# A change to a kernel

A Trainium2 kernel in raw Bass. Each change is traced through the code before it is run; then its result is given, and at the end why.

## The inputs

From the reference program:

~~~python
kernel_name = 'mk_macaron_d2_jaxref_r8_2c658b'
~~~

The reference program's inputs, by name, type and shape:

~~~text
L0_attn_x: float32 [8, 512, 128]
L0_attn_ln_gamma: float32 [128]
L0_attn_ln_beta: float32 [128]
L0_attn_in_proj_w: float32 [128, 512]
L0_attn_conv_w: float32 [256, 4]
L0_attn_conv_b: float32 [256]
L0_attn_x_proj_w: float32 [256, 40]
L0_attn_dt_proj_w: float32 [8, 256]
L0_attn_dt_proj_b: float32 [256]
L0_attn_A_log: float32 [256, 16]
L0_attn_D: float32 [256]
L0_attn_out_proj_w: float32 [256, 128]
L0_attn_glu_w: float32 [128, 256]
L0_attn_glu_b: float32 [256]
L0_ffn_W_gate: float32 [128, 8]
L0_ffn_W1: float32 [8, 128, 512]
L0_ffn_b1: float32 [8, 512]
L0_ffn_W2: float32 [8, 512, 128]
L0_ffn_b2: float32 [8, 128]
L1_attn_Wqkv: float32 [384, 128]
L1_attn_bqkv: float32 [384]
L1_attn_Wout: float32 [128, 128]
L1_attn_bout: float32 [128]
L1_ffn_w1s: float32 [128, 512]
L1_ffn_w2s: float32 [128, 512]
L1_ffn_w3s: float32 [512, 128]
L1_ffn_W1: float32 [8, 128, 512]
L1_ffn_W2: float32 [8, 128, 512]
L1_ffn_W3: float32 [8, 512, 128]
L1_ffn_Wg: float32 [128, 8]
~~~

## The kernel

This version passes the check below. Parts that the changes do not touch are left out, as marked.

~~~python
from contextlib import ExitStack
import numpy as np
import concourse.bass as bass
from concourse import mybir
F32 = mybir.dt.float32
F32R = mybir.dt.float32r
ALU = mybir.AluOpType
ACT = mybir.ActivationFunctionType
AX = mybir.AxisListType
NSEQ, SEQ, D = 8, 512, 128
P = 128
NT = SEQ // P
EPS = 1e-5
E = 8
HID = 512
HC = HID // P
INNER, NST, RANK, TAPS = 256, 16, 8, 4
NH = INNER // P
# ... lines 19 to 50 left out
def ln_tiles(sb, tag=""):
# ... lines 52 to 62 left out
def root(eng, T, eps):
    return eng.activation(T["sd"][:], T["mv"][:, :, 1], ACT.Sqrt, bias=eps[:, 0:1])
def normed(eng, T, dst, src):
    for k in range(NT):
        x = eng.tensor_scalar(dst[:, k, :], src[:, k, :], T["mv"][:, k, 0:1], T["rs"][:, k:k + 1], ALU.subtract, ALU.mult)
    return x
def transposes(eng, out, src, ident):
    for k in range(NT):
        x = eng.transpose(out[:, k * P:(k + 1) * P], src[:, k, :], ident[:])
    return x
def three(eng, out, ahi, alo, bhi, blo):
    eng.matmul(out, ahi, bhi, start=True, stop=False)
    eng.matmul(out, ahi, blo, start=False, stop=False)
    return eng.matmul(out, alo, bhi, start=False, stop=True)
def consts(nc, S, sb):
    C = dict(ident=sb("ident", [P, P]), eps=sb("eps", [P, 1]), one=sb("one", [P, 1]), pow2=sb("pow2", [P, E]))
    zeroed = S.count("ident_zeroed")
    def pool(eng):
        eng.memset(C["ident"][:], 0.0).then_inc(zeroed.sem)
        eng.wait_ge(zeroed.sem, zeroed.at(0))
        eng.affine_select(out=C["ident"][:], in_=C["ident"][:], compare_op=ALU.not_equal, fill=1.0,
                          base=0, pattern=[[-1, P]], channel_multiplier=1)
        eng.memset(C["one"][:], 1.0)
        eng.memset(C["eps"][:], EPS)
        for e in range(E):
            eng.memset(C["pow2"][:, e:e + 1], float(1 << (E - 1 - e)))
    with nc.Block() as block:
        block.gpsimd(pool)
    return C
def ffn0_weights(a):
    return dict(up=lambda e: a["L0_ffn_W1"][e], down=lambda e: a["L0_ffn_W2"][e].rearrange("(c p) d -> p c d", p=P),
                gate=a["L0_ffn_W_gate"], b1=a["L0_ffn_b1"].rearrange("e (c p) -> (e c) p", p=P), b2=a["L0_ffn_b2"])
class Bank:
    def __init__(self, psum):
        self.psum, self.free = psum, None
    def wait(self, eng):
        if self.free is not None:
            eng.wait_ge(*self.free)
class Side:
    def __init__(self, eng, pieces, places, back=-1):
        self.eng, self.pieces, self.places, self.back, self.begun = eng, pieces, places, back, {}
    def step(self, v):
        s, j = divmod(v, E * HC)
        s -= self.back
        if 0 <= s < NSEQ:
            if s not in self.begun:
                self.begun[s] = self.pieces(self.eng, s)
            for _ in range(self.places.count(j)):
                next(self.begun[s], None)
def weave(*parts):
    slot, live = min(first for first, _ in parts), list(parts)
    while live:
        for part in list(live):
            if slot >= part[0] and next(part[1], "end") == "end":
                live.remove(part)
        slot += 1
def ffn0_up(nc, S, sb, w, raw):
    W = dict(up_hi=sb("up_hi", [P, E, HID], F32R), up_lo=sb("up_lo", [P, E, HID], F32R), dn=sb("dn", [P, E, HC, D]), wg=sb("wg", [P, E]),
             b1=sb("b1", [P, E, HC]), b1_rows=sb("b1_rows", [E * HC, P]), b2=sb("b2", [E, D]))
    W["small"] = S.dma("f0_small_loaded", 1, ("wg", "b1", "b2"))
    W["raw_ld"] = [S.dma(f"f0_raw{r}_loaded", 2) for r in range(4)]
    W["dn_ld"] = [S.dma(f"f0_down{e}_loaded") for e in range(E)]
    W["split"] = S.count("f0_weights_split", E, ("hi", "lo"))
    W["b1_T"], W["b1_at"] = S.count("f0_b1_turned"), S.count("f0_b1_ready")
    split, raw_ld = W["split"], W["raw_ld"]
    def sync_small(eng):
        eng.dma_start(W["wg"][:], w["gate"]).then_inc(W["small"].sem, 16)
        eng.dma_start(W["b1_rows"][:], w["b1"]).then_inc(W["small"].sem, 16)
        eng.dma_start(W["b2"][:], w["b2"]).then_inc(W["small"].sem, 16)
    def sync_experts(eng):
        for e in range(E):
            if e >= 4:
                eng.wait_ge(split.sem, split.at(e - 4, "lo"))
            eng.dma_start(raw[e % 4][:], w["up"](e)).then_inc(raw_ld[e % 4].sem, 16)
            eng.dma_start(W["dn"][:, e, :, :], w["down"](e)).then_inc(W["dn_ld"][e].sem, 16)
    def pool(eng):
        for e in range(E):
            eng.wait_ge(raw_ld[e % 4].sem, raw_ld[e % 4].at(e // 4))
            eng.tensor_copy(W["up_hi"][:, e, :], raw[e % 4][:]).then_inc(split.sem)
            eng.wait_ge(split.sem, split.at(e, "hi"))
# ... lines 143 to 149 stand in the diff
    xn, xT = sb("xn" + tag, [P, NT, D]), sb("xT" + tag, [P, SEQ])
    xT_hi = [sb(f"xT_hi{p}" + tag, [P, SEQ], F32R) for p in range(2)]
    xT_lo = [sb(f"xT_lo{p}" + tag, [P, SEQ], F32R) for p in range(2)]
    lg, top = sb("lg" + tag, [P, NT, E]), sb("top" + tag, [P, NT, 8])
    sel, ex, den = sb("sel" + tag, [P, NT, E]), sb("ex" + tag, [P, NT, E]), sb("den" + tag, [P, NT])
    mk = [sb(f"mk{p}" + tag, [P, NT, E]) for p in range(2)]
    mkT = sb("mkT" + tag, [E, SEQ])
    hf = [sb(f"hf{r}" + tag, [P, SEQ]) for r in range(NR)]
    n = "f0" + tag
    pd = S.count(n + "_prep_dve", NSEQ, ("stats", "mv", "rs", "out", "lo", "lg", "top", "sel", "sub", "pick", "sum", "rec", "mk"))
    pa = S.count(n + "_prep_act", NSEQ, ("sd", "xT", "hi", "exp"))
    pp = S.count(n + "_prep_pe", NSEQ, ("T", "gate"))
    up_done, relu, y_done = S.count(n + "_up_done", END), S.count(n + "_relu_done", END), S.count(n + "_down_done", END)
# ... lines 163 to 169 stand in the diff
        XB.wait(eng)
        transposes(eng, XB.psum, xn, C["ident"]).then_inc(pp.sem)
        XB.free = (pd.sem, pd.at(s, "lo"))
        yield
        eng.wait_ge(pa.sem, pa.at(s, "xT"))
        if s == 0:
            eng.wait_ge(W["small"].sem, W["small"].at(0, "b2"))
        XB.wait(eng)
        for k in range(NT):
            x = eng.matmul(XB.psum[:, k * E:(k + 1) * E], xT[:, k * P:(k + 1) * P], W["wg"][:], start=True, stop=True)
        x.then_inc(pp.sem)
        XB.free = (pd.sem, pd.at(s, "lg"))
        yield
    def prep_act(eng, s):
        q = s % 2
        eng.wait_ge(pd.sem, pd.at(s, "mv"))
        root(eng, T, C["eps"]).then_inc(pa.sem)
        yield
        if s >= 1:
            eng.wait_ge(pp.sem, pp.at(s - 1, "gate"))
        eng.wait_ge(pp.sem, pp.at(s, "T"))
        eng.copy(xT[:], XB.psum[:]).then_inc(pa.sem)
        yield
        if s >= 2:
            eng.wait_ge(up_done.sem, up_done.at((s - 1) * NJ - 1))
        eng.copy(xT_hi[q][:], XB.psum[:]).then_inc(pa.sem)
        yield
        eng.wait_ge(pd.sem, pd.at(s, "sub"))
        eng.activation(ex[:], lg[:], ACT.Exp).then_inc(pa.sem)
        yield
    def prep_dve(eng, s):
        q = s % 2
        eng.wait_ge(*x_ready(s))
        bn_stats(eng, T, x_at(s)).then_inc(pd.sem)
        yield
        eng.wait_ge(pd.sem, pd.at(s, "stats"))
        bn_mean(eng, T).then_inc(pd.sem)
        yield
        eng.wait_ge(pa.sem, pa.at(s, "sd"))
        eng.reciprocal(T["rs"][:], T["sd"][:]).then_inc(pd.sem)
        yield
        if s >= 1:
            eng.wait_ge(pp.sem, pp.at(s - 1, "T"))
        eng.wait_ge(pd.sem, pd.at(s, "rs"))
        normed(eng, T, xn, x_at(s)).then_inc(pd.sem)
        yield
        eng.wait_ge(pa.sem, pa.at(s, "hi"))
        eng.tensor_tensor(xT_lo[q][:], XB.psum[:], xT_hi[q][:].bitcast(F32), ALU.subtract).then_inc(pd.sem)
        yield
        eng.wait_ge(pp.sem, pp.at(s, "gate"))
        eng.tensor_copy(lg[:], XB.psum[:, 0:NT * E].rearrange("p (k e) -> p k e", e=E)).then_inc(pd.sem)
        yield
        eng.wait_ge(pd.sem, pd.at(s, "lg"))
        eng.memset(T["tick"][:], 0.0)
        for k in range(NT):
            x = eng.max(top[:, k, :], lg[:, k, :])
        x.then_inc(pd.sem)
        yield
        second, first = top[:, :, 1:2].to_broadcast([P, NT, E]), top[:, :, 0:1].to_broadcast([P, NT, E])
        eng.wait_ge(pd.sem, pd.at(s, "top"))
        eng.tensor_tensor(sel[:], lg[:], second, ALU.is_ge).then_inc(pd.sem)
        yield
        eng.wait_ge(pd.sem, pd.at(s, "sel"))
        eng.tensor_tensor(lg[:], lg[:], first, ALU.subtract).then_inc(pd.sem)
        yield
        eng.wait_ge(pa.sem, pa.at(s, "exp"))
        eng.tensor_tensor(ex[:], ex[:], sel[:], ALU.mult).then_inc(pd.sem)
        yield
        eng.wait_ge(pd.sem, pd.at(s, "pick"))
        eng.reduce_sum(den[:], ex[:], AX.X).then_inc(pd.sem)
        yield
        eng.wait_ge(pd.sem, pd.at(s, "sum"))
        eng.reciprocal(den[:], den[:]).then_inc(pd.sem)
        yield
        eng.wait_ge(pd.sem, pd.at(s, "rec"))
        eng.scalar_tensor_tensor(mk[q][:], ex[:], 0.5 / E, den[:, :, None].to_broadcast([P, NT, E]), ALU.mult, ALU.mult).then_inc(pd.sem)
        yield
    def pe(eng):
        side = Side(eng, prep_pe, PREP_PE)
        for v in SLOTS:
            if 0 <= v < END:
                s, j = divmod(v, NJ)
                e, c = divmod(j, HC)
                H, h, q = HB[hbank(v)], slice(c * P, (c + 1) * P), s % 2
                if j == 0:
                    eng.wait_ge(pd.sem, pd.at(s, "lo"))
                if s == 0 and c == 0:
                    eng.wait_ge(W["split"].sem, W["split"].at(e, "lo"))
                H.wait(eng)
                three(eng, H.psum[:], W["up_hi"][:, e, h], W["up_lo"][:, e, h], xT_hi[q][:], xT_lo[q][:]).then_inc(up_done.sem)
                H.free = (relu.sem, relu.at(v))
            if LEAD <= v < END + LEAD:
                J = v - LEAD
                s, j = divmod(J, NJ)
                e, c = divmod(j, HC)
                Y, r = YB[ybank(J // HC)], J % NR
                if s == 0 and c == 0:
                    eng.wait_ge(W["dn_ld"][e].sem, W["dn_ld"][e].at(0))
                if c == 0:
                    Y.wait(eng)
                eng.wait_ge(relu.sem, relu.at(J))
                for k in range(NT):
                    t = slice(k * P, (k + 1) * P)
                    x = eng.matmul(Y.psum[:, t], hf[r][:, t], W["dn"][:, e, c, :], start=c == 0 and k == 0, stop=c == HC - 1 and k == NT - 1, skip_group_check=True)
                x.then_inc(y_done.sem)
                if c == HC - 1:
                    Y.free = (acc_done.sem, acc_done.at(J // HC))
            s, j = divmod(v, NJ)
            if 0 <= s < NSEQ and j == 2:
                eng.wait_ge(pd.sem, pd.at(s, "mk"))
                XB.wait(eng)
                for k in range(NT):
                    x = eng.transpose(XB.psum[0:E, k * P:(k + 1) * P], mk[s % 2][:, k, :], C["ident"][:])
                x.then_inc(bias_p.sem)
                XB.free = (bias_a.sem, bias_a.at(s))
            if 0 <= s < NSEQ and j == 4:
                XB.wait(eng)
                for k in range(NT):
                    x = eng.matmul(XB.psum[:, k * P:(k + 1) * P], mkT[:, k * P:(k + 1) * P], W["b2"][:], start=True, stop=True)
                x.then_inc(bias_p.sem)
                XB.free = (bias_d.sem, bias_d.at(s))
            side.step(v)
            yield
    def act(eng):
        side = Side(eng, prep_act, PREP_ACT)
        for v in SLOTS:
            s, j = divmod(v, NJ)
            if 0 <= v < END:
                e, c = divmod(j, HC)
                if v == 0:
                    eng.wait_ge(W["b1_at"].sem, W["b1_at"].at(0))
                if v >= NR:
                    eng.wait_ge(y_done.sem, y_done.at(v - NR))
                eng.wait_ge(up_done.sem, up_done.at(v))
                eng.activation(hf[v % NR][:], HB[hbank(v)].psum[:], ACT.Relu, bias=W["b1"][:, e, c:c + 1]).then_inc(relu.sem)
                if j == 3:
                    if s >= 1:
                        eng.wait_ge(bias_p.sem, bias_p.at(s - 1, "mm"))
                    eng.wait_ge(bias_p.sem, bias_p.at(s, "T"))
                    eng.copy(mkT[:], XB.psum[0:E, :]).then_inc(bias_a.sem)
            side.step(v)
            yield
# ... lines 312 to 318 stand in the diff
                q = s % 2
                if c == HC - 1:
                    eng.wait_ge(y_done.sem, y_done.at(J))
                    if e == 0:
                        eng.wait_ge(pd.sem, pd.at(s, "mk"))
                        eng.wait_ge(*acc_ready(s))
                    elif e == 1:
                        eng.wait_ge(bias_d.sem, bias_d.at(s))
                    else:
                        eng.wait_ge(acc_done.sem, acc_done.at(s * E + e - 1))
                    Y = YB[ybank(J // HC)].psum
                    for k in range(NT):
                        x = eng.scalar_tensor_tensor(acc[q][:, k, :], Y[:, k * P:(k + 1) * P], mk[q][:, k, e:e + 1], acc[q][:, k, :], ALU.mult, ALU.add)
                    x.then_inc(acc_done.sem)
                if j == HC:
                    eng.wait_ge(bias_p.sem, bias_p.at(s, "mm"))
                    eng.wait_ge(acc_done.sem, acc_done.at(s * E))
                    eng.tensor_tensor(acc[q][:], acc[q][:], XB.psum[:].rearrange("p (k d) -> p k d", d=D), ALU.add).then_inc(bias_d.sem)
            side.step(v)
            yield
    def x_read(s):
        return pd.sem, pd.at(s, "out")
    def done(s):
        return acc_done.sem, acc_done.at(s * E + E - 1)
    return dict(pe=pe, act=act, dve=dve, x_read=x_read, done=done, slots=SLOTS)
def mamba(S, C, sb, a, x_at, x_ready, o, o_free, rows_dram, da, da_free, PD, PH, XM):
    NJ, RA, RP, RB = NST * NH, 4, 3, 3
    END, LAG = NSEQ * NJ, 2
    XW = RANK + 2 * NST
    def two(name, shape):
        return [sb(name + str(p) + "_m", shape) for p in range(2)]
    T = ln_tiles(sb, "_m")
    w_in, w_x = sb("w_in", [P, 2 * INNER]), sb("w_x", [P, NH, XW])
    w_dt2, w_out = sb("w_dt2", [RANK, INNER]), sb("w_out", [P, NH, D])
    w_glu, b_glu, ones = sb("w_glu", [P, 2 * D]), sb("b_glu", [1, 2 * D]), sb("ones", [1, P], F32R)
    ones_f, b_hi, b_lo = sb("ones_f", [1, P]), sb("b_hi", [1, 2 * D], F32R), sb("b_lo", [1, 2 * D], F32R)
    rows, cols = sb("rows", [8, P]), sb("cols", [P, 8])
    a_neg, conv_w, cv = sb("a_neg", [P, NH, NST]), sb("conv_w", [P, NH, TAPS]), [sb(f"cv{h}", [P, SEQ]) for h in range(NH)]
    tap = sb("tap", [P, SEQ])
    xn, xm, skip = sb("xn_m", [P, NT, D]), sb("xm_m", [P, NT, D]), two("skip", [P, NT, D])
    hT, xi = sb("hT", [P, SEQ]), sb("xi", [P, NH, TAPS - 1 + SEQ])
    u, sz = two("u", [P, NH, SEQ]), two("sz", [P, NH, SEQ])
    xdb = sb("xdb", [XW, SEQ])
    dt, du = two("dt", [P, NH, SEQ]), two("du", [P, NH, SEQ])
    ph = [sb(f"ph{r}", [P, SEQ]) for r in range(RP)]
    bt = [sb(f"bt{r}", [P, SEQ]) for r in range(RB)]
    ct = [sb(f"ct{r}", [P, SEQ]) for r in range(RB)]
    y = two("y", [P, NH, SEQ])
    gT, sg = sb("gT", [P, SEQ]), sb("sg", [P, NT, D])
    GAM, BET, CB, DV, DB = 0, 1, 2, 4, 6
    vec_ld, mat_ld = S.dma("m_vectors_loaded", 5), S.dma("m_weights_loaded", 8)
    zeroed = S.count("m_zeroed", 1, ("ones", "one_r", "xi", "b_hi", "b_lo"))
    rows_T, a_exp = S.count("m_rows_turned"), S.count("m_a_exp")
    ready = S.count("m_consts_ready", 1, ("cols", "a"))
    pd = S.count("m_prep_dve", NSEQ, ("stats", "mv", "rs", "out", "skip", "stats2", "mv2", "rs2", "out2", "h", "sp0", "du0", "sp1", "du1"))
    pa = S.count("m_prep_act", NSEQ, ("sd", "sd2", "e0", "e1", "e2", "e3", "u0", "u1", "x", "v0", "a0", "x0", "v1", "a1", "x1", "l0", "l1"))
    pp = S.count("m_prep_pe", NSEQ, ("T", "in0", "in1", "in2", "in3", "x", "dt0", "dt1"))
    pm = S.count("m_prep_tap", NSEQ, ("m01", "m11", "m02", "m12", "m03", "m13"))
    pc = S.count("m_prep_pool", NSEQ, ("t00", "t10", "t01", "t11", "t02", "t12", "t03", "t13"))
    kept = S.dma("m_rows_kept", NSEQ)
    b_ld, c_ld = [S.dma(f"m_b{r}_spread", END) for r in range(RB)], [S.dma(f"m_c{r}_spread", END) for r in range(RB)]
    da_done, db_done = S.count("m_decay_done", END), S.count("m_db_done", END)
    hs_done, ph_done, ys_done = S.count("m_scan_done", END), S.count("m_ph_done", END), S.count("m_ysum_done", NSEQ * (NJ - NH))
    td = S.count("m_tail_dve", NSEQ, ("yd0", "yd1", "y20", "y21", "go0", "go1", "fin"))
    tp, ta = S.count("m_tail_pe", NSEQ, ("op", "gl0", "gl1")), S.count("m_tail_act", NSEQ, ("gT", "sg0", "sg1"))
    PREP_PE = (14, 16, 17, 18, 19, 25, 27, 28)
    PREP_ACT = (10, 12, 17, 18, 19, 20, 24, 24, 26, 28, 28, 28, 29, 29, 29, 29, 29)
    PREP_DVE = (9, 9, 11, 11, 11, 11, 11, 13, 13, 15, 30, 30, 30, 30)
    PREP_POOL = (19, 19, 20, 20, 21, 21, 22, 22)
    TAIL_PE, TAIL_ACT, TAIL_DVE = (3, 5, 7), (4, 6, 8), (1, 1, 2, 2, 6, 8, 8)
    SLOTS = range(-NJ, END + 10)
    def row(ap):
        return ap.rearrange("(h p) -> h p", p=P)
    def sync_weights(eng):
        eng.dma_start(rows[GAM:GAM + 1, :], row(a["L0_attn_ln_gamma"])).then_inc(vec_ld.sem, 16)
        eng.dma_start(rows[BET:BET + 1, :], row(a["L0_attn_ln_beta"])).then_inc(vec_ld.sem, 16)
        eng.dma_start(rows[CB:CB + 2, :], row(a["L0_attn_conv_b"])).then_inc(vec_ld.sem, 16)
        eng.dma_start(rows[DV:DV + 2, :], row(a["L0_attn_D"])).then_inc(vec_ld.sem, 16)
        eng.dma_start(rows[DB:DB + 2, :], row(a["L0_attn_dt_proj_b"])).then_inc(vec_ld.sem, 16)
        eng.dma_start(w_in[:], a["L0_attn_in_proj_w"]).then_inc(mat_ld.sem, 16)
# ... lines 399 to 407 left out
    def sync(eng):
        for v in SLOTS:
            s, j = divmod(v, NJ)
# ... lines 411 to 414 left out
            if v % NH == 0 and 0 <= N < END // NH:
# ... lines 416 to 421 left out
            if v % NH == 1 and 0 <= N < END // NH:
# ... lines 423 to 426 left out
    def pool(eng):
# ... lines 428 to 436 left out
        for v in SLOTS:
            if 0 <= v - LAG < END and (v - LAG) % NJ >= NH:
# ... lines 439 to 455 left out
    def prep_pe(eng, s):
# ... lines 457 to 459 left out
        transposes(eng, XM.psum, xm, C["ident"]).then_inc(pp.sem)
# ... lines 461 to 481 left out
    def prep_act(eng, s):
        q = s % 2
        eng.wait_ge(pd.sem, pd.at(s, "mv"))
        root(eng, T, C["eps"]).then_inc(pa.sem)
        yield
        eng.wait_ge(pd.sem, pd.at(s, "mv2"))
        root(eng, T, C["eps"]).then_inc(pa.sem)
# ... lines 489 to 514 left out
        for h in range(NH):
            if s >= 2 and h == 0:
                eng.wait_ge(db_done.sem, db_done.at((s - 1) * NJ - 1))
# ... lines 518 to 526 left out
        for h in range(NH):
            eng.wait_ge(pa.sem, pa.at(s, f"x{h}"))
            eng.activation(du[q][:, h, :], du[q][:, h, :], ACT.Ln, bias=C["one"][:, 0:1]).then_inc(pa.sem)
            yield
    def prep_dve(eng, s):
        q = s % 2
        eng.wait_ge(*x_ready(s))
        bn_stats(eng, T, x_at(s)).then_inc(pd.sem)
# ... lines 535 to 542 left out
        normed(eng, T, xn, x_at(s)).then_inc(pd.sem)
        yield
        eng.wait_ge(pd.sem, pd.at(s, "out"))
        eng.tensor_tensor(skip[q][:], x_at(s)[:], xn[:], ALU.add).then_inc(pd.sem)
# ... lines 547 to 592 left out
    G = XM.psum[:].rearrange("p (k c) -> p k c", k=2)
    def tail_act(eng, s):
# ... lines 595 to 599 left out
        for i in range(2):
# ... lines 601 to 603 left out
            eng.activation(sg[:, 2 * i:2 * i + 2, :], G[:, :, D:2 * D], ACT.Sigmoid).then_inc(ta.sem)
            yield
    def tail_dve(eng, s):
        q = s % 2
        for h in range(NH):
            eng.wait_ge(*summed(s * NJ + NJ - NH + h))
# ... lines 610 to 615 left out
        for i in range(2):
# ... lines 617 to 619 left out
            eng.tensor_tensor(o[q][:, 2 * i:2 * i + 2, :], G[:, :, 0:D], sg[:, 2 * i:2 * i + 2, :], ALU.mult).then_inc(td.sem)
# ... lines 621 to 624 left out
    def decay(eng, J):
        s, j = divmod(J, NJ)
# ... lines 627 to 632 left out
        eng.activation(da[J % RA][:], dt[s % 2][:, j % NH, :], ACT.Exp, scale=a_neg[:, j % NH, j // NH:j // NH + 1]).then_inc(da_done.sem)
    def times_b(eng, J):
        s, j = divmod(J, NJ)
        N = J // NH
        if j == 0:
            eng.wait_ge(pd.sem, pd.at(s, "du1"))
        if J >= 1:
            eng.wait_ge(hs_done.sem, hs_done.at(J - 1))
        eng.wait_ge(b_ld[N % RB].sem, b_ld[N % RB].at(N // RB))
        eng.tensor_tensor(PD[:], du[s % 2][:, j % NH, :], bt[N % RB][:], ALU.mult).then_inc(db_done.sem)
    def scan(eng, J):
        eng.wait_ge(da_done.sem, da_done.at(J))
        eng.wait_ge(db_done.sem, db_done.at(J))
        if J >= 1:
            eng.wait_ge(ph_done.sem, ph_done.at(J - 1))
        eng.tensor_tensor_scan(PH[:], da[J % RA][:], PD[:], 0.0, ALU.mult, ALU.add).then_inc(hs_done.sem)
    def times_c(eng, J):
        s, j = divmod(J, NJ)
        N, n, h = J // NH, j // NH, j % NH
        eng.wait_ge(hs_done.sem, hs_done.at(J))
        eng.wait_ge(c_ld[N % RB].sem, c_ld[N % RB].at(N // RB))
        if n == 0:
            if s >= 2 and h == 0:
                eng.wait_ge(tp.sem, tp.at(s - 2, "op"))
            out = y[s % 2][:, h, :]
        else:
            if J >= RP and (J - RP) % NJ >= NH:
                eng.wait_ge(*summed(J - RP))
            out = ph[J % RP][:]
        eng.tensor_tensor(out, PH[:], ct[N % RB][:], ALU.mult).then_inc(ph_done.sem)
    def summed(J):
        s, j = divmod(J, NJ)
        return ys_done.sem, ys_done.at(s * (NJ - NH) + j - NH)
    def ysum(eng, J):
        s, j = divmod(J, NJ)
        eng.wait_ge(ph_done.sem, ph_done.at(J))
        if j >= 2 * NH:
            eng.wait_ge(*summed(J - NH))
        eng.tensor_tensor(y[s % 2][:, j % NH, :], y[s % 2][:, j % NH, :], ph[J % RP][:], ALU.add).then_inc(ys_done.sem)
    def pe(eng):
        side, late = Side(eng, prep_pe, PREP_PE), Side(eng, tail_pe, TAIL_PE, 1)
        for v in SLOTS:
            if v == -NJ:
                eng.wait_ge(vec_ld.sem, vec_ld.at(4))
                eng.transpose(XM.psum[:, 0:8], rows[0:8, :], C["ident"][0:8, 0:8]).then_inc(rows_T.sem)
                XM.free = (ready.sem, ready.at(0, "cols"))
            late.step(v)
            side.step(v)
            yield
    def act(eng):
        side, late = Side(eng, prep_act, PREP_ACT), Side(eng, tail_act, TAIL_ACT, 1)
        for v in SLOTS:
            if v == -NJ:
                eng.wait_ge(mat_ld.sem, mat_ld.at(7))
                eng.activation(a_neg[:], a_neg[:], ACT.Exp).then_inc(a_exp.sem)
            if 0 <= v + 1 < END:
                decay(eng, v + 1)
            late.step(v)
            side.step(v)
            yield
    def dve(eng):
        side, late = Side(eng, prep_dve, PREP_DVE), Side(eng, tail_dve, TAIL_DVE, 1)
        for v in SLOTS:
            if v == -NJ:
                eng.wait_ge(rows_T.sem, rows_T.at(0))
                eng.tensor_copy(cols[:], XM.psum[:, 0:8]).then_inc(ready.sem)
                eng.wait_ge(a_exp.sem, a_exp.at(0))
                eng.tensor_scalar(a_neg[:], a_neg[:], -1.0, None, ALU.mult).then_inc(ready.sem)
            if 0 <= v < END:
                scan(eng, v)
            if 0 <= v + 1 < END:
                times_b(eng, v + 1)
            if 0 <= v < END:
                times_c(eng, v)
            late.step(v)
            side.step(v)
            yield
    def x_read(s):
        return pd.sem, pd.at(s, "skip")
    def done(s):
# ... lines 713 to 719 stand in the diff
            return ctx.enter_context(nc.sbuf_tensor(name, shape, dt))
        B = [Bank(b) for b in bank]
        HB, YB, PD, PH, XB, XM = B[0:2], B[2:4], bank[4], bank[5], B[6], B[7]
        raw = [sb(f"raw{r}", [P, HID]) for r in range(4)]
        xp, zero = sb("xp", [P, NT, D]), sb("zero", [P, D])
        acc, o = [[sb(f"{n}{p}", [P, NT, D]) for p in range(2)] for n in ("acc", "o")]
        rows_dram = [nc.dram_tensor(f"bc_rows{p}", [2 * NST, SEQ], F32, kind="Internal").ap() for p in range(2)]
        x_ld, acc_ld = S.dma("f0_x_loaded", NSEQ), S.dma("f0_acc_loaded", NSEQ)
        out_st, zeroed, cleared = S.dma("f0_out_stored", NSEQ), S.count("f0_zero_ready"), S.dma("f0_xs_cleared", 4)
        W = ffn0_up(nc, S, sb, f0, raw)
        def first(k, until):
            return k % 2 if until <= LB else 0
        def second(k, since):
            return k % 2 if since >= END + 2 else 1
        A = ffn0(S, C, sb, W, "a", lambda s: xp, lambda s: (x_ld.sem, x_ld.at(s)), acc, lambda s: (acc_ld.sem, acc_ld.at(s)),
                 lambda J: first(J, J + 1), lambda G: first(G, 4 * G + 6), HB, YB, XB)
# ... lines 736 to 742 stand in the diff
            W["sync_experts"](eng)
            M["sync_weights"](eng)
            for v in A["slots"]:
                s, j = divmod(v, NJ)
                if j == 0 and s < NSEQ:
                    if s >= 2:
                        eng.wait_ge(*M["x_read"](s - 2))
                    eng.dma_start(acc[s % 2][:], tokens(xin, s)).then_inc(acc_ld.sem, 16)
                if j == 26 and s + 2 < NSEQ:
                    eng.wait_ge(*A["x_read"](s + 1))
                    eng.dma_start(xp[:], tokens(xin, s + 2)).then_inc(x_ld.sem, 16)
                if j == 8 and s < NSEQ and s % 2 == 0:
                    i = s // 2
                    eng.wait_ge(zeroed.sem, zeroed.at(0))
                    eng.dma_start(xs[i * CLEAR * P:(i + 1) * CLEAR * P, :].rearrange("(k p) d -> p k d", p=P),
                                  zero[:, None, :].to_broadcast([P, CLEAR, D])).then_inc(cleared.sem, 16)
                yield
# ... lines 760 to 766 stand in the diff
        def sync(eng):
            weave((-12, sync_a(eng)), (LM - NJ, M["sync"](eng)), (LB - 12, sync_b(eng)))
            eng.wait_ge(cleared.sem, cleared.at(3))
            eng.wait_ge(out_st.sem, out_st.at(NSEQ - 1))
        def pool(eng):
            W["pool"](eng)
            eng.memset(zero[:], 0.0).then_inc(zeroed.sem)
            M["pool"](eng)
        def act(eng):
            weave((-12, A["act"](eng)), (LM - NJ, M["act"](eng)), (LB - 12, F["act"](eng)))
# ... lines 777 to 783 stand in the diff
            XB.free = (W["b1_at"].sem, W["b1_at"].at(0))
            weave((-12, A["pe"](eng)), (LM - NJ, M["pe"](eng)), (LB - 12, F["pe"](eng)))
        with nc.Block() as block:
            block.sync(sync)
            block.gpsimd(pool)
            block.scalar(act)
            block.vector(dve)
            block.tensor(pe)
def attention(nc, S, C, bank, xin, xout, a):
    NB, KP = SEQ // QB, SEQ + 2 * PAD
    BB = 4
    UB = 2 * BB
    GU = HG * NB // UB
    NU = NSEQ * GU
    VW = HG * HD + 1
    PVW = 96
    scale = float(1.0 / np.sqrt(np.float32(HD)))
    with ExitStack() as ctx:
        def sb(name, shape, dt=F32):
            return ctx.enter_context(nc.sbuf_tensor(name + "_a", shape, dt))
        def two(name, shape):
            return [sb(name + str(p), shape) for p in range(2)]
        T = ln_tiles(sb)
        w_q, w_k = sb("w_q", [P, HG, P]), sb("w_k", [P, HG, P])
        w_v, w_o = sb("w_v", [P, D]), sb("w_o", [P, D])
        b_rows, b_cols = sb("b_rows", [2 * HG, P]), sb("b_cols", [P, 2 * HG])
        b_vo, b_all = sb("b_vo", [1, 2 * D]), sb("b_all", [P, 2, D])
        ones, band = sb("ones", [1, P]), sb("band", [P, KW])
        own, fold = sb("own", [P, HG * HD]), sb("fold", [P, QB])
        xp, xn = sb("xp", [P, NT, D]), sb("xn", [P, NT, D])
        xT = sb("xT", [P, KP])
        qd = [[sb(f"qd{p}{g}", [P, NB, HG, QB]) for g in range(HG)] for p in range(2)]
        kT = [[sb(f"kT{p}{g}", [P, KP]) for g in range(HG)] for p in range(2)]
        vb = two("vb", [KW, NB * HG * VW + PVW - VW])
        vb4 = [v[:, 0:NB * HG * VW].rearrange("p (b g c) -> p b g c", b=NB, g=HG) for v in vb]
        sc = [sb(f"s{r}", [P, UB, KW]) for r in range(4)]
        mx = [sb(f"mx{r}", [P, UB]) for r in range(4)]
        pT, rc = two("pT", [KW, UB, P]), two("rc", [P, UB])
        o1, oT, o = two("o1", [P, UB, HG * HD]), sb("oT", [P, SEQ]), two("o", [P, NT, D])
        BS, BT, BO, BZ, BX = bank[0:2], bank[2:4], bank[4], bank[5], bank[6:8]
        zeroed = S.count("a_zeroed", 1, ("w_q", "w_k", "b_rows", "ones"))
        small, mats = S.dma("a_biases_loaded", 2), S.dma("a_weights_loaded", 6)
        tri = S.count("a_masks", 1, ("band", "own", "fold") + tuple(f"{n}{r}" for n in ("ge", "le", "own", "fold") for r in range(HG)))
        padded, vb_one, qd_zero = S.count("a_pads_zeroed"), S.count("a_values_set", 2), S.count("a_queries_zeroed", 8)
        bias_p, bias_d = S.count("a_bias_pe", 1, ("cols", "all")), S.count("a_bias_dve", 1, ("cols", "all"))
        x_ld, ox_ld, out_st = S.dma("a_x_loaded", NSEQ), S.dma("a_skip_loaded", NSEQ), [S.dma(f"a_out{p}_stored", NSEQ // 2) for p in range(2)]
        ln_d, ln_a = S.count("a_norm_dve", NSEQ, ("stats", "mv", "rs", "out")), S.count("a_norm_act", NSEQ)
        pp = S.count("a_prep_pe", NSEQ, ("T", "m0", "m1", "m2", "m3", "vm0", "vm1", "vm2", "vm3", "m4", "m5", "m6", "m7"))
        pa = S.count("a_prep_act", NSEQ, ("xT", "e0", "e2", "e4", "e6"))
        pd = S.count("a_prep_dve", NSEQ, ("e1", "e3", "v0", "v1", "v2", "v3", "e5", "e7"))
        bz_zero = S.count("a_bz_zeroed")
        sc_done, sm_done, sub_done = S.count("a_scores_done", NU * 2), S.count("a_masked", NU * 2), S.count("a_max_dve", NU, ("max", "sub"))
        exp_done, turned, pT_done = S.count("a_exp_done", NU), S.count("a_p_turned", NU * 2), S.count("a_p_copied", NU * 2)
        pv_done, on_done = S.count("a_pv_done", NU * 2), S.count("a_out_dve", NU, ("rc", "on", "om"))
        ot_done = S.count("a_fold_done", NU)
        oc_done, op_done, r_done, ob_done = S.count("a_oT_copied", NSEQ), S.count("a_proj_done", NSEQ), S.count("a_row_done", NSEQ), S.count("a_bias_added", NSEQ)
        wT = a["L1_attn_Wqkv"]
        def heads(wx):
            return wx[:].rearrange("p g (r c) -> p (g r) c", r=HG)[:, :, 0:HD]
        def sync(eng):
            eng.dma_start(xp[:], tokens(xin, 0)).then_inc(x_ld.sem, 16)
            eng.dma_start(w_v[:], wT[:, 2 * D:3 * D]).then_inc(mats.sem, 16)
            eng.dma_start(w_o[:], a["L1_attn_Wout"]).then_inc(mats.sem, 16)
            eng.dma_start(b_vo[:, 0:D], a["L1_attn_bqkv"][2 * D:3 * D].rearrange("(o n) -> o n", o=1)).then_inc(mats.sem, 16)
            eng.dma_start(b_vo[:, D:2 * D], a["L1_attn_bout"].rearrange("(o n) -> o n", o=1)).then_inc(mats.sem, 16)
            eng.wait_ge(zeroed.sem, zeroed.at(0, "w_k"))
            for k, wx in enumerate((w_q, w_k)):
                eng.dma_start(heads(wx), wT[:, k * D:(k + 1) * D].rearrange("p (h c) -> p h c", c=HD)).then_inc(mats.sem, 16)
            eng.wait_ge(zeroed.sem, zeroed.at(0, "b_rows"))
            for k in range(2):
                eng.dma_start(b_rows[k * HG:(k + 1) * HG, :].rearrange("g (r c) -> g r c", r=HG)[:, :, 0:HD],
                              a["L1_attn_bqkv"][k * D:(k + 1) * D].rearrange("(g r c) -> g r c", g=HG, r=HG)).then_inc(small.sem, 16)
            for s in range(1, 3):
                eng.wait_ge(ln_d.sem, ln_d.at(s - 1, "out"))
                eng.dma_start(xp[:], tokens(xin, s)).then_inc(x_ld.sem, 16)
            for s in range(NSEQ):
                if s >= 1:
                    eng.wait_ge(r_done.sem, r_done.at(s - 1))
                    eng.dma_start(tokens(xout, s), o[(s - 1) % 2][:]).then_inc(out_st[(s - 1) % 2].sem, 16)
                if s >= 2:
# ... lines 864 to 910 left out
        def prep_pe(eng, s, name):
            q, X = s % 2, BANK[name]
            if name == "T":
# ... lines 914 to 918 left out
                transposes(eng, X, xn, C["ident"]).then_inc(pp.sem)
# ... lines 920 to 1037 left out
        def norm_act(eng, s):
            eng.wait_ge(ln_d.sem, ln_d.at(s, "mv"))
            root(eng, T, C["eps"]).then_inc(ln_a.sem)
# ... lines 1041 to 1062 left out
        def less_max(eng, u):
            X, M = sc[u % 4], mx[u % 4]
            eng.wait_ge(sm_done.sem, sm_done.at(2 * u + 1))
            eng.reduce_max(M[:], X[:], AX.X).then_inc(sub_done.sem)
            eng.wait_ge(sub_done.sem, sub_done.at(u, "max"))
            eng.tensor_tensor(X[:], X[:], M[:, :, None].to_broadcast([P, UB, KW]), ALU.subtract).then_inc(sub_done.sem)
# ... lines 1069 to 1071 left out
        def turn(eng, u, c):
# ... lines 1073 to 1076 left out
            for j in range(BB):
                x = eng.transpose(BT[c][0:KW, j * P:(j + 1) * P], sc[u % 4][:, c * BB + j, :], C["ident"][:])
# ... lines 1079 to 1118 left out
        def pe(eng):
            eng.wait_ge(small.sem, small.at(1))
            eng.transpose(BX[0][:, 0:2 * HG], b_rows[:], C["ident"][0:2 * HG, 0:2 * HG]).then_inc(bias_p.sem)
# ... lines 1122 to 1222 left out
def ffn1(nc, S, C, bank, xin, xout, w, xs, ys, tag):
    NU, U, R = 2, 4, 4
    U32, I32 = mybir.dt.uint32, mybir.dt.int32
    with ExitStack() as ctx:
        def sb(name, shape, dt=F32):
            return ctx.enter_context(nc.sbuf_tensor(name + tag, shape, dt))
# ... lines 1229 to 1235 left out
        dn = sb("dn", [P, E + 1, HC, D])
# ... lines 1237 to 1256 left out
        HB, HT, XB, YB = bank[0:4], bank[4:6], bank[6], bank[7]
# ... lines 1258 to 1270 left out
        sup, sgel, shf = S.count("f1_shared_up", NSEQ * HC), S.count("f1_shared_gelu", NSEQ * HC), S.count("f1_shared_hidden", NSEQ * HC)
        sdn, sacc = S.count("f1_shared_down", NSEQ * HC), S.count("f1_shared_acc", NSEQ)
# ... lines 1273 to 1313 left out
        def prep_pe(eng, s):
# ... lines 1315 to 1318 left out
            transposes(eng, HB[q], xn[q], C["ident"]).then_inc(pp[q].sem)
# ... lines 1320 to 1329 left out
        def prep_act(eng, s):
# ... lines 1331 to 1333 left out
            root(eng, T[q], C["eps"]).then_inc(pa[q].sem)
            yield
            eng.wait_ge(pp[q].sem, pp[q].at(i, "T"))
            eng.copy(xT[q][:], HB[q][:]).then_inc(pa[q].sem)
            yield
            eng.copy(xT_hi[:, cols], HB[q][:]).then_inc(pa[q].sem)
# ... lines 1340 to 1346 left out
        def prep_dve(eng, s):
# ... lines 1348 to 1364 left out
            eng.tensor_tensor(xT_lo[:, cols], HB[q][:], xT_hi[:, cols].bitcast(F32), ALU.subtract).then_inc(pd[q].sem)
# ... lines 1366 to 1369 left out
        def pe1(eng):
# ... lines 1371 to 1375 left out
            eng.matmul(XB[:, 0:TILES * E], tri[:], ohr[:], start=True, stop=True).then_inc(ranked.sem)
            eng.matmul(YB[:, 0:TILES * E], one_r[:], ohr[:], start=True, stop=True).then_inc(ranked.sem)
# ... lines 1378 to 1385 left out
        def dve1(eng):
# ... lines 1387 to 1389 left out
            pow2 = C["pow2"][:, None, :].to_broadcast([P, TILES, E])
# ... lines 1391 to 1407 left out
            eng.tensor_copy(tot[:], YB[:, 0:TILES * E].rearrange("p (t e) -> p e t", e=E)).then_inc(rt.sem)
# ... lines 1409 to 1430 left out
            eng.tensor_tensor(wt[:], XB[:, 0:TILES * E].rearrange("p (t e) -> p t e", e=E), exc[:].rearrange("p e t -> p t e"), ALU.add).then_inc(rt.sem)
# ... lines 1432 to 1456 left out
        def pe2(eng):
            for J in range(NSEQ * HC + 2):
                if J < NSEQ * HC:
                    s, c = divmod(J, HC)
# ... lines 1461 to 1463 left out
                    for u in range(NU):
                        x = three(eng, HB[2 * r + u][:], up_hi[u][:, E, h], up_lo[u][:, E, h], xT_hi[:, at], xT_lo[:, at])
                    x.then_inc(sup.sem)
                if J >= 2:
                    s, c = divmod(J - 2, HC)
# ... lines 1469 to 1471 left out
                    for k in range(NT):
                        t = slice(k * P, (k + 1) * P)
                        x = eng.matmul(HT[s % 2][:, t], hf[(J - 2) % 4][:, t], dn[:, E, c, :], start=c == 0 and k == 0, stop=c == HC - 1 and k == NT - 1, skip_group_check=True)
                    x.then_inc(sdn.sem)
        def act2(eng):
            for q in range(2):
                eng.dma_start(xp[q][:], tokens(xin, q)).then_inc(x_ld[q].sem, 16)
            for J in range(NSEQ * HC):
# ... lines 1480 to 1483 left out
                eng.activation(gel[r][:], HB[2 * r][:], ACT.Gelu).then_inc(sgel.sem)
                s = J // HC - 1
                if J % HC == 2 and s >= 0 and s + 2 < NSEQ:
                    eng.wait_ge(sacc.sem, sacc.at(s))
                    eng.dma_start(xp[s % 2][:], tokens(xin, s + 2)).then_inc(x_ld[s % 2].sem, 16)
        def dve2(eng):
            by_slot = te[:].rearrange("o (n u) -> o n u", u=U)
            for J in range(NSEQ * HC + 2):
                if J < NSEQ * HC:
# ... lines 1493 to 1496 left out
                    eng.tensor_tensor(hf[J % 4][:], gel[r][:], HB[2 * r + 1][:], ALU.mult).then_inc(shf.sem)
                if J >= 2 and (J - 2) % HC == HC - 1:
                    s = (J - 2) // HC
# ... lines 1500 to 1523 left out
        def turn_in(eng, h):
# ... lines 1525 to 1527 left out
            eng.transpose(XB[:, 0:P], xg[h % R][:], C["ident"][:]).then_inc(t_T.sem)
        def pe3(eng):
# ... lines 1530 to 1532 left out
            for h in range(RT + 2):
                if h < RT:
# ... lines 1535 to 1541 left out
                    for u in range(NU):
                        hi, lo = (t[u][:, bass.ds(e, 1), :].rearrange("p a n -> p (a n)") for t in (up_hi, up_lo))
                        x = three(eng, HB[2 * r + u][:], x_hi[h % R][:], x_lo[h % R][:], hi, lo)
# ... lines 1545 to 1547 left out
                if 1 <= h <= RT:
# ... lines 1549 to 1552 left out
                    for c in range(HC):
                        x = eng.transpose(HT[r][:, c * P:(c + 1) * P], hf[r][:, c * P:(c + 1) * P], C["ident"][:])
                    x.then_inc(t_ht.sem)
                if h >= 2:
# ... lines 1557 to 1560 left out
                    for c in range(HC):
                        x = eng.matmul(YB[:, 0:D], hT[r][:, c * P:(c + 1) * P], dn[:, bass.ds(e, 1), c, :].rearrange("p a n -> p (a n)"), start=c == 0, stop=c == HC - 1)
                    x.then_inc(t_dn.sem)
        def hi_in(eng, h):
# ... lines 1565 to 1567 left out
            eng.copy(x_hi[h % R][:], XB[:, 0:P]).then_inc(t_hi.sem)
        def act3(eng):
            hi_in(eng, 0)
            hi_in(eng, 1)
            for h in range(RT + 1):
                if h < RT:
# ... lines 1574 to 1577 left out
                    eng.activation(gel[r][:], HB[2 * r][:], ACT.Gelu).then_inc(t_gel.sem)
# ... lines 1579 to 1586 left out
        def lo_in(eng, h):
            eng.wait_ge(t_hi.sem, t_hi.at(h))
            eng.tensor_tensor(x_lo[h % R][:], XB[:, 0:P], x_hi[h % R][:].bitcast(F32), ALU.subtract).then_inc(t_lo.sem)
        def dve3(eng):
            lo_in(eng, 0)
            lo_in(eng, 1)
            for h in range(RT + 2):
                if h < RT:
# ... lines 1595 to 1598 left out
                    eng.tensor_tensor(hf[r][:], gel[r][:], HB[2 * r + 1][:], ALU.mult).then_inc(t_hf.sem)
                if h + 2 < RT:
                    lo_in(eng, h + 2)
                if h >= 2:
# ... lines 1603 to 1606 left out
                    eng.tensor_copy(yb[r], YB[:, 0:D]).then_inc(t_yc.sem)
# ... lines 1608 to 1616 left out
        def dve4(eng):
            for g in range(NSEQ):
                A, Y = acc_all[:, tokens_at(g), :], xn_all[:, tokens_at(g), :]
                eng.wait_ge(gathered[g].sem, gathered[g].at(NT - 1))
                eng.scalar_tensor_tensor(A, Y, 0.5, A, ALU.mult, ALU.add).then_inc(summed.sem)
# ... lines 1622 to 1636 left out
def program(nc, a, out):
    with ExitStack() as ctx:
        S = Signals(nc, ctx)
        C = consts(nc, S, lambda name, shape, dt=F32: ctx.enter_context(nc.sbuf_tensor(name, shape, dt)))
        bank = [ctx.enter_context(nc.psum_tensor(f"bank{b}", [P, SEQ], F32)) for b in range(8)]
# ... lines 1642 to 1646 left out
        front(nc, S, C, bank, x[0], x[1], a, f0, xs)
        ffn1(nc, S, C, bank, x[1], x[2], f1, xs, ys, "_f1")
        attention(nc, S, C, bank, x[2], x5, a)
        ffn1(nc, S, C, bank, x5[SEQ:, :], out, f1, xs, ys, "_f1b")
# ... lines 1651 to 1668 left out
~~~

## The check

Each version is built for the chip and then run in the instruction-level simulator with its race detector on. The run must end, and the outputs must be finite and agree with the reference within bounds. A version can fail by a data race, a semaphore race, a deadlock, NaN or inf, wrong values, a read of memory that it has not written, or a refusal by the build. The simulator fills memory that was never written with NaN and refuses most reads of bytes that still belong to an earlier tile.

## Change 1, to the kernel above

~~~diff
--- before.py
+++ after.py
@@ -143,7 +143,7 @@
             eng.tensor_tensor(W["up_lo"][:, e, :], raw[e % 4][:], W["up_hi"][:, e, :].bitcast(F32), ALU.subtract).then_inc(split.sem)
     W.update(sync_small=sync_small, sync_experts=sync_experts, pool=pool)
     return W
-def ffn0(S, C, sb, W, tag, x_at, x_ready, acc, acc_ready, hbank, ybank, HB, YB, XB):
+def ffn0(S, C, sb, W, tag, x_at, x_ready, acc, acc_ready, hbank, ybank, HB, YB, XB, late=0):
     NJ, NR, LEAD = E * HC, 3, 2
     END = NSEQ * NJ
     T = ln_tiles(sb, tag)
@@ -163,7 +163,7 @@
     acc_done = S.count(n + "_acc_done", NSEQ * E)
     bias_p, bias_a, bias_d = S.count(n + "_bias_pe", NSEQ, ("T", "mm")), S.count(n + "_bias_act", NSEQ), S.count(n + "_bias_dve", NSEQ)
     PREP_PE, PREP_ACT, PREP_DVE = (25, 27), (23, 26, 26, 29), (22, 22, 24, 24, 27, 28, 28, 28, 28, 30, 30, 30, 30)
-    SLOTS = range(-12, END + 6)
+    SLOTS = range(-12, END + 7)
     def prep_pe(eng, s):
         q = s % 2
         eng.wait_ge(pd.sem, pd.at(s, "out"))
@@ -312,7 +312,7 @@
     def dve(eng):
         side = Side(eng, prep_dve, PREP_DVE)
         for v in SLOTS:
-            J = v - LEAD
+            J = v - LEAD - late
             s, j = divmod(J, NJ)
             if 0 <= J < END:
                 e, c = divmod(j, HC)
@@ -713,7 +713,7 @@
         return td.sem, td.at(s, "fin")
     return dict(pe=pe, act=act, dve=dve, sync=sync, pool=pool, sync_weights=sync_weights, x_read=x_read, done=done)
 def front(nc, S, C, bank, xin, xout, a, f0, xs):
-    NJ, LM, LB = E * HC, 56, 110
+    NJ, LM, LB = E * HC, 57, 112
     END = NSEQ * NJ
     with ExitStack() as ctx:
         def sb(name, shape, dt=F32):
@@ -736,7 +736,7 @@
         M = mamba(S, C, sb, a, lambda s: acc[s % 2], A["done"], o, lambda s: (out_st.sem, out_st.at(s - 2)), rows_dram,
                   raw, (W["split"].sem, W["split"].at(E - 1, "lo")), PD, PH, XM)
         F = ffn0(S, C, sb, W, "b", lambda s: o[s % 2], M["done"], o, M["done"],
-                 lambda J: second(J, LB + J), lambda G: second(G, LB + 4 * G), HB, YB, XB)
+                 lambda J: second(J, LB + J), lambda G: second(G, LB + 4 * G), HB, YB, XB, late=1)
         def sync_a(eng):
             eng.dma_start(xp[:], tokens(xin, 0)).then_inc(x_ld.sem, 16)
             W["sync_small"](eng)
@@ -760,7 +760,7 @@
         def sync_b(eng):
             for v in F["slots"]:
                 s, j = divmod(v, NJ)
-                if s >= 1 and j == 3:
+                if s >= 1 and j == 4:
                     eng.wait_ge(*F["done"](s - 1))
                     eng.dma_start(tokens(xout, s - 1), o[(s - 1) % 2][:]).then_inc(out_st.sem, 16)
                 yield
@@ -777,7 +777,7 @@
         def dve(eng):
             eng.wait_ge(W["b1_T"].sem, W["b1_T"].at(0))
             eng.tensor_copy(W["b1"][:].rearrange("p e c -> p (e c)"), XB.psum[:, 0:E * HC]).then_inc(W["b1_at"].sem)
-            weave((-12, A["dve"](eng)), (LM - NJ, M["dve"](eng)), (LB - 12, F["dve"](eng)))
+            weave((LB - 12, F["dve"](eng)), (LM - NJ, M["dve"](eng)), (-12, A["dve"](eng)))
         def pe(eng):
             eng.wait_ge(W["small"].sem, W["small"].at(0, "b2"))
             eng.transpose(XB.psum[:, 0:E * HC], W["b1_rows"][:], C["ident"][0:E * HC, 0:E * HC]).then_inc(W["b1_T"].sem)
~~~

### Trace

1. The diff, hunk by hunk.
 - `ffn0(..., late=0)`: a new parameter.
 - `SLOTS = range(-12, END + 7)`: one more slot, the last being 262, for A, F and the sync loops that use `slots`.
 - `J = v - LEAD - late` in `dve`: moves the accumulate and the bias add (YB, XB, `acc`, `acc_done`, `bias_d`).
 - `LM, LB = 57, 112`: start slots of M and F; LB is also the threshold in `first` and enters the slots passed to `second`.
 - F gets `late=1`.
 - `sync_b` stores at `j == 4`, not 3 (`o`, `out_st`).
 - The DVE `weave` now goes F, M, A within a slot. ACT and PE keep A, M, F.

2. `late` and the range. NJ = 32, END = 256. For F, local slot v handles J = v-3. J = 0 is at v = 3, J = 131 at 134, J = 255 at 258. The last slot is 262, so every accumulate is issued. The bias add (`j == HC`, J = 32s+4) is at local 32s+7. It waits for `bias_p` "mm", which PE issues at 32s+4. Negative J gives no work because of `0 <= J < END`. The extra slot 262 has s = 8, j = 6: no branch with `s < NSEQ` opens, and `Side.step` sees s = 9. Closed.

3. HB handover. Does F share HB[1] with A unordered? A takes `first(J, J + 1)`. J = 111 gives until 112 <= 112, bank 1; J = 112 gives 113, bank 0. F's J = 0 is at global 112, where `second` gives 1. `Bank.free` was set by A at slot 111 to `relu.at(111)`, and `H.wait(eng)` precedes F's matmul. At the far end F takes bank 0 from J = 146, global 258, behind `relu.at(255)` of A. Closed by `H.wait`.

4. YB handover. `first(G, 4G + 6)`: G = 25 (106) is bank 1, G = 26 (110) is bank 0, G = 27 (114) is bank 0. F's G = 0 writes YB[1] from global 114 after waiting for A's `acc_done.at(25)`. `second(G, 112 + 4G)`: G = 36 gives 256, bank 1; G = 37 gives 260 and is odd, bank 1; G = 38 is bank 0, and `Y.wait` then holds A's `acc_done.at(63)`. DVE picks its bank with the same `ybank(J // HC)`, so `late` does not shift the bank read. Closed.

5. Deadlock through the late accumulate? While F has only bank 1, PE at local 4G+2 waits `acc_done.at(G - 1)`. DVE issues that accumulate at J = 4G-1, so v = 4G+2, the same slot. For G = 1, PE waits at local 6 and DVE issues at local 6. The DVE accumulate waits `y_done.at(3)`, issued by PE at local 5. F now stands first in the DVE slot, so nothing else of that slot is ahead of it; ahead is only slot g-1. No cycle from this edge alone.

6. Do DVE parts M and A of slot g lead back to PE F of slot g? A's accumulate waits `y_done(J)` from PE A of slot g, which precedes PE F of slot g. PE A there waits `relu(J)` of slot g-2, a bank's `relu` of g-1 or earlier, or `acc_done(G - 1)` from DVE slot 4G+1 against PE slot 4G+2. M's "go0" at 6 waits ACT "sg0" at 6; ACT runs A first, and A's relu waits `up_done(g)` from PE A. "sg0" follows PE "gl0" at 5. ACT F's relu waits `up_done` of F, which PE issues before that slot's `Y.wait`. Every path from slot g ends in PE A of g or in g-1, so no cycle shows. Some waits of M's tail and prep are left out; their local slots are unchanged.

7. A to M. M's prep of s starts at local 32(s-1)+9, global 57+32s-23 = 32s+34. It waits A's `done(s)`, issued by DVE at 32s+33. Does the new order put the wait ahead of its increment in the same queue? At the old LM = 56 both would fall in slot 33, and M now precedes A. With 57 the wait is one slot later: s = 0: 33, 34; s = 7: 257, 258. Closed by `LM = 57`.

8. M to F. "fin" of s is at local 32(s+1)+8, global 32s+97. F's "stats" is at local 32(s-1)+22, global 32s+102. s = 0: 97 then 102; s = 7: 321 then 326. F comes before M on DVE, yet five slots lie between. F's first slot is global 100, and its first prep at local -10 is inside the range. Closed.

9. XB, shared by A and F. By global slot mod 32, A holds it 2-3 (turned mask), 4-6 (bias), 25-27 (T to "lo") and 27-28 (gate to "lg"). F is offset 112 mod 32 = 16: bias T 18-19, mm 20 to DVE 7+16 = 23, T 25+16 = 9 to 11, gate 11 to 12. No holds overlap, and PE still guards each with `XB.wait`. "lo" waits `pa` "hi", so DVE's read follows ACT's two reads of that bank. Closed.

10. F's own prep across engines: sd 23 after mv 22; rs 24; T 25 after out 24; hi 26; lo 27; gate 27 after xT 26; lg to sub 28; exp 29; pick to mk 30. Each engine crossing takes at least one slot, so F coming first on DVE breaks none.

11. Same-buffer reuse. `mk[q]` for s is written at local 32(s-1)+30, while the last accumulate of s-2 is at 32(s-1)+2, one slot later than before and still ahead on the same queue. That accumulate's completion is also waited: `mk` of s lies behind "hi" of s, whose `up_done.at((s-1)*NJ-1)` postdates PE's Y waits only for earlier groups, so this is not proof for the last group. What carries it is DVE: the accumulates of s-1 stand between and wait `acc_done` and `bias_d`, and `acc_done.at((s-1)*E)` counts past those of s-2. The accumulate of s-1, e = 1 is at local 32(s-1)+10, before 30. Closed. `hf[r]` is guarded by `y_done`, untouched by `late`.

12. Stores of `o`. F's `done(s-1)` is DVE local 32s+2; `sync_b` waits at 32s+4. The last one, s = 8, is at v = 260, inside the range, and the final `out_st.at(NSEQ - 1)` can be met. M rewrites `o[q]` for s at local 32(s+1)+6, global 32s+95, after `out_st.at(s - 2)`. That store is issued at 112+32(s-1)+4 = 32s+84, after its accumulate at 32s+82. For s = 2: 146, 148, then 159. No cycle, and the DMA's full count is awaited, which the Trainium skill (DMA: Bandwidth & Descriptors) requires for landed data. F's in-place update waits `pd` "mk", after "out" read `o`.

13. Loads of `acc`. `sync_a` at 32s waits M's "skip" of s-2, at global 57+32(s-3)+11 = 32s-28. A first accumulates into it at 32s+5, behind `acc_ready`. M's sync lines are partly left out; only their start moved. `raw` as `da`: the first decay is one slot later, still behind `da_free` as passed in.

14. Weighing. No SBUF, semaphore or operand is added. The riskiest points are PE's same-slot wait on F's late accumulate, closed by the DVE order with F first, and M's wait on A's `done`, closed by `LM = 57`. What remains is a hidden wait in M's left-out lines. The forecast is that the version runs to the end with the reference's values.

Verdict before the run: it passes the check (chance of passing: 92 in 100).

### Result

The version passed the check.

## Why change 1 passed

A near version deadlocked:

~~~text
DeadlockException: Deadlock detected!
simulate(): machine quiescent with 64 timeline(s) still parked — deadlock:
  core 0 I-128: parked on SemWait { wait: SyncWait { sync_type: semaphore, id: 139, ant_name: Some("m_prep_act"), wait_mode: sem_ge_imm, wait_value: Some(9), wait_reg: None }, receive_overhead_ns: 0 }
  core 0 I-1813: parked on SemWait { wait: SyncWait { sync_type: semaphore, id: 138, ant_name: Some("m_prep_dve"), wait_mode: sem_ge_imm, wait_value: Some(2), wait_reg: None }, receive_overhead_ns: 8 }
[cut]
~~~

From that version to this one:

~~~diff
--- before.py
+++ after.py
@@ -714,5 +714,5 @@
     return dict(pe=pe, act=act, dve=dve, sync=sync, pool=pool, sync_weights=sync_weights, x_read=x_read, done=done)
 def front(nc, S, C, bank, xin, xout, a, f0, xs):
-    NJ, LM, LB = E * HC, 56, 110
+    NJ, LM, LB = E * HC, 57, 112
     END = NSEQ * NJ
     with ExitStack() as ctx:
~~~

The easiest place to break is the DVE queue, where `weave((LB - 12, F["dve"](eng)), (LM - NJ, M["dve"](eng)), (-12, A["dve"](eng)))` now issues M ahead of A within a slot. M's `eng.wait_ge(*x_ready(s))` waits for A's `done(s)`, and A's last accumulate of `s` is issued at slot 32s+33. M's wait sits at local 32(s-1)+9. With `LM = 57` that is slot 32s+34, so the accumulate is already ahead in the queue.

With 56 both fall in slot 33 for s = 0. DVE then stops at M's wait, and the accumulate that would satisfy it stands behind it in the same queue. The rule comes from the code: a wait must not precede, on its own in-order queue, the only increment that can meet it.

The near version's message fits. `m_prep_dve` awaited at 2 is likely ACT's wait for `pd.at(0, "mv")`, which follows the "stats" that never ran. `m_prep_act` awaited at 9 is likely a wait for "x" of sequence 0, further down the same chain. Both are consequences, and the printed part does not name the parked DVE wait. LB moved from 110 to 112 in the same edit, but M's collision with A does not use LB. LM = 57 with LB = 110 was not run.

On a chip. No chip run of this version is shown, and a pass in the simulator leaves that open.

The trace in hindsight. Step 7 decided it: it gives slots 33 and 34 for s = 0, 257 and 258 for s = 7, and names the collision that 56 would cause. Step 10 is false in "Each engine crossing takes at least one slot": PE's gate at 27 runs `XB.wait(eng)` on `pd.at(s, "lo")`, and DVE issues "lo" at 27 too. Step 6 leaves that same-slot edge out, so "Every path from slot g ends in PE A of g or in g-1" is incomplete: PE A of g can itself wait on DVE A of g, behind F and M. The pass shows no cycle closes there in the simulator. Steps 6 and 13 leaned on partly left-out M lines; the run settles that no hidden wait there deadlocks.

To carry over. When the order of woven parts on one in-order queue is reversed, recompute the slot of every wait between those parts on that queue: a same-slot wait that was safe behind its producer needs a later slot once it comes first.
